# A change to a kernel

A Trainium2 kernel in raw Bass. Each change is traced through the code before it is run; then its result is given, and at the end why.

## The inputs

From the reference program:

~~~python
kernel_name = 'mk_dlrm_tower_d1_rec_r8_270b8a'
~~~

The reference program's inputs, by name, type and shape:

~~~text
dense_ctx: float32 [2048, 16]
ids: int32 [2048, 27]
tbl_0: float32 [12500, 128]
tbl_1: float32 [1250, 128]
tbl_2: float32 [1250, 128]
tbl_3: float32 [125000, 128]
tbl_4: float32 [1250, 128]
tbl_5: float32 [1000, 128]
tbl_6: float32 [12500, 128]
tbl_7: float32 [1250, 128]
tbl_8: float32 [1250, 128]
tbl_9: float32 [12500, 128]
tbl_10: float32 [1250, 128]
tbl_11: float32 [1000, 128]
tbl_12: float32 [12500, 128]
tbl_13: float32 [12500, 128]
tbl_14: float32 [1250, 128]
tbl_15: float32 [1000, 128]
tbl_16: float32 [12500, 128]
tbl_17: float32 [1000, 128]
tbl_18: float32 [1000, 128]
tbl_19: float32 [12500, 128]
tbl_20: float32 [1250, 128]
tbl_21: float32 [12500, 128]
tbl_22: float32 [1250, 128]
tbl_23: float32 [1250, 128]
tbl_24: float32 [1000, 128]
tbl_25: float32 [1000, 128]
tbl_26: float32 [1000, 128]
W_top1: float32 [367, 512]
b_top1: float32 [512]
W_top2: float32 [512, 256]
b_top2: float32 [256]
W_top3: float32 [256, 1]
~~~

## The kernel

This version passes the check below. Lines that stand in the diff are not repeated here, as marked.

~~~python
import numpy as np
# ... lines 2 to 9 stand in the diff
PICKED_ROWS = {5: 1000, 11: 1000, 15: 1000, 17: 1000, 18: 1000, 24: 1000, 25: 1000, 26: 1000, 1: 1250, 2: 1250}
PICKED = list(PICKED_ROWS)
GATHERED = [f for f in range(FEATURES) if f not in PICKED]
NP, NG = len(PICKED), len(GATHERED)
ORDER = GATHERED + PICKED
# ... lines 15 to 28 stand in the diff
ANCHORS = FEATURES // PARTS
PAIRS = ANCHORS * SHIFTS
DENSE_IN = [11, 5, 0]
PART_ROWS = [PAIRS + d for d in DENSE_IN]
H1, H2 = 512, 256
H1C, H2C = H1 // 128, H2 // 128
MLP = H1C + H2C + 1
PER_BANK = 4
BANKFULS = [GATHERED[a:a + PER_BANK] for a in range(0, NG, PER_BANK)]
NB = len(BANKFULS)
TRIPS = [(2 * u, 2 * u + 2) for u in range(UNITS - 1)] + [(TILES - 2, TILES - 1), (TILES - 1, TILES)]
WHOLE = UNITS - 1
ZT_TILES = 4
def first_layer_rows():
    rows = []
    dense = FEATURES * (FEATURES - 1) // 2
    for part in range(PARTS):
        for i in range(part * ANCHORS, (part + 1) * ANCHORS):
            for k in range(1, SHIFTS + 1):
                a, b = sorted((ORDER[i], ORDER[(i + k) % FEATURES]))
                rows.append(b * (b - 1) // 2 + a)
        rows += range(dense, dense + DENSE_IN[part])
        dense += DENSE_IN[part]
        rows += [-1] * (128 - PART_ROWS[part])
    return np.array(rows)
def row_numbers():
    return np.concatenate([n * np.arange(128)[:, None] + np.arange(n)[None, :] for n in CHUNKS], axis=1)
def build(nc, ids, picked_ids, tables, picked_tables, denseT, w1, b1, w2, b2, w3, ident_in, row_of_in, zeros_in, out):
    from contextlib import ExitStack
    import concourse.bass as bass
    from concourse import mybir
    from concourse.alu_op_type import AluOpType as ALU
    F32, F32R, I32, U32 = mybir.dt.float32, mybir.dt.float32r, mybir.dt.int32, mybir.dt.uint32
    ACT = mybir.ActivationFunctionType
    ctx = ExitStack()
    with ctx:
        def sb(name, shape, dt=F32):
            return ctx.enter_context(nc.sbuf_tensor(name, shape, dt))
        def pb(name, banks=1):
            return ctx.enter_context(nc.psum_tensor(name, [128, 512] if banks == 1 else [128, banks, 512], F32))
        def sem(name):
            return ctx.enter_context(nc.semaphore(name))
# ... lines 71 to 83 stand in the diff
        w1s = sb("w1s", [128, PARTS, H1])
        w2s = sb("w2s", [128, H1C, H2])
        w3s = sb("w3s", [128, H2C])
        b1s = sb("b1s", [128, H1C])
        b2s = sb("b2s", [128, H2C])
        h1 = sb("h1", [128, H1C, UNIT])
        h2 = sb("h2", [128, H2C, UNIT])
# ... lines 91 to 99 stand in the diff
        weights_loaded = sem("weights_loaded")
        table_loaded = [sem(f"table_loaded{k}") for k in range(NP)]
        ids_loaded = [sem(f"ids_loaded{k}") for k in range(ID_SLOTS)]
# ... lines 103 to 108 stand in the diff
        pairs_packed = sem("pairs_packed")
        zturn_filled, zT_copied = sem("zturn_filled"), sem("zT_copied")
# ... lines 111 to 136 stand in the diff
            for n in range(TILES):
                if n < 2:
                    pool.wait_ge(index_loaded[n], 16)
                for a, f in enumerate(GATHERED):
                    if n >= 2 and a % PER_BANK == 0:
                        pool.wait_ge(turned_filled, NB * (n - 2) + a // PER_BANK + 1)
                    pool.indirect_dma_start(
                        rows[:, n % 2, a, :], None, tables[f],
                        bass.IndirectOffsetOnAxis(ap=index[:, n, f:f + 1].bitcast(U32), axis=0),
                    ).then_inc(gathered[n % 2][a // PER_BANK], 16)
        @block.sync
# ... lines 148 to 158 stand in the diff
                    sp.wait_ge(layer_filled, MLP * (u - 2) + H1C)
                at = 0
                for part, d in enumerate(DENSE_IN):
                    if d:
                        sp.dma_start(zT[PAIRS:PAIRS + d, part, u % 2 * UNIT:(u % 2 + 1) * UNIT],
                                     denseT[at:at + d, u * UNIT:(u + 1) * UNIT]).then_inc(dense_loaded[u % 2], 16)
                        at += d
            def store_y(trip):
                t0, t1 = TRIPS[trip]
                sp.wait_ge(layer_copied, MLP * (trip + 1))
                sp.dma_start(out[t0 * TILE:t1 * TILE, :].rearrange("b o -> o b"),
                             ys[:, trip % 2, 0:(t1 - t0) * TILE]).then_inc(y_stored[trip % 2], 16)
# ... lines 171 to 185 stand in the diff
            sp.dma_start(w3s[:, :], w3).then_inc(weights_loaded, 16)
            sp.dma_start(b1s[:, :], b1).then_inc(weights_loaded, 16)
            sp.dma_start(b2s[:, :], b2).then_inc(weights_loaded, 16)
            for part in range(1, PARTS):
                r = PART_ROWS[part]
# ... lines 191 to 205 stand in the diff
        @block.scalar
        def _(act):
            act.dma_start(row_of[:, :], row_of_in).then_inc(row_of_loaded, 16)
            act.dma_start(ident[:, :], ident_in).then_inc(ident_loaded, 16)
            def split_high(k):
# ... lines 211 to 243 stand in the diff
                if n >= 1:
                    act.wait_ge(zturn_filled, n)
                flat = pairs[:, :, :].rearrange("p j i -> p (j i)")
                by_anchor = bass.AP(flat.tensor, flat.offset + GROUP,
                                    [list(flat.ap[0]), [GROUP + 1, FEATURES], [GROUP, SHIFTS]])
                nc.scalar.copy(packed[:, :, :], by_anchor).then_inc(pairs_packed, 1)
# ... lines 250 to 259 stand in the diff
                bank, n = layer_place(trip, m)
                if m < H1C:
                    op = nc.scalar.activation(h1[:, m, 0:n], bank[:, 0:n], ACT.Relu, bias=b1s[:, m:m + 1])
                elif m < H1C + H2C:
                    op = nc.scalar.activation(h2[:, m - H1C, 0:n], bank[:, 0:n], ACT.Relu,
                                              bias=b2s[:, m - H1C:m - H1C + 1])
                else:
                    if trip >= 2:
                        act.wait_ge(y_stored[trip % 2], 16 * (trip // 2))
                    op = nc.scalar.copy(ys[:, trip % 2, 0:n], bank[0:1, 0:n])
# ... lines 270 to 336 stand in the diff
            for m in range(H1C, MLP):
                copy_layer(WHOLE, m)
            copy_turned(n, 3)
            copy_turned(n, 4)
            pack(n)
            copy_zT(n)
            for m in range(MLP):
                copy_layer(WHOLE + 1, m)
        @block.vector
        def _(dve):
# ... lines 347 to 364 stand in the diff
                nc.vector.tensor_tensor(lo[:, part], raw_of(k), hi[:, part].bitcast(F32),
                                        ALU.subtract).then_inc(lo_split, 1)
            def regroup(n):
                dve.wait_ge(dots_filled, 2 * (n + 1))
                if n >= 1:
                    dve.wait_ge(pairs_packed, n)
                by_pair = dots[:, :, 0:HALF * FEATURES].rearrange("p h (q j) -> p j h q", q=HALF)
# ... lines 372 to 388 stand in the diff
                pe.wait_ge(gathered[n % 2][j], 16 * len(BANKFULS[j]) * (n // 2 + 1))
                if NB * n + j >= 2:
                    pe.wait_ge(turned_copied, NB * n + j - 1)
                for c in range(len(BANKFULS[j])):
                    op = nc.tensor.transpose(turned[(NB * n + j) % 2][:, c * TILE:(c + 1) * TILE],
                                             rows[:, n % 2, j * PER_BANK + c, :], ident[:, :])
                op.then_inc(turned_filled, 1)
# ... lines 396 to 415 stand in the diff
                if h == 0:
                    pe.wait_ge(turned_copied, NB * (n + 1))
                    pe.wait_ge(picked_placed, n + 1)
                    if n == 0:
                        pe.wait_ge(dots_cleared, 1)
                    else:
                        pe.wait_ge(dots_regrouped, n)
                for q in range(HALF):
# ... lines 424 to 439 stand in the diff
                if m == 0:
                    pe.wait_ge(zT_copied, t1)
                    pe.wait_ge(dense_loaded[min(trip, WHOLE) % 2], 32 * (min(trip, WHOLE) // 2 + 1))
                bank, n = layer_place(trip, m)
                result = MLP * trip + m
# ... lines 445 to 455 stand in the diff
                elif m < H1C + H2C:
                    a = (m - H1C) * 128
                    terms = [(w2s[:, c, a:a + 128], h1[:, c, 0:n]) for c in range(H1C)]
                else:
                    terms = [(w3s[:, c:c + 1], h2[:, c, 0:n]) for c in range(H2C)]
                to = bank[0:128 if m < MLP - 1 else 1, 0:n]
# ... lines 462 to 515 stand in the diff
            for m in range(H1C, MLP):
                dense_layer(WHOLE, m)
            turn_rows(n, 3)
            turn_rows(n, 4)
            dot_products(n, 0)
            dot_products(n, 1)
            turn_pairs(n)
            for m in range(MLP):
                dense_layer(WHOLE + 1, m)
def kernel(**inputs):
    import concourse.bacc as bacc
    from concourse import mybir
    from concourse.bass_utils import run_bass_kernel_spmd
    nc = bacc.Bacc("TRN2", target_bir_lowering=False, num_devices=1)
    ids = np.ascontiguousarray(inputs["ids"])
    w1 = np.asarray(inputs["W_top1"])
    w1 = np.concatenate([w1, np.zeros((1, H1), w1.dtype)])
    arrays = {
        "ids": ids,
        "picked_ids": np.ascontiguousarray(ids.T[PICKED]),
        "denseT": np.ascontiguousarray(np.asarray(inputs["dense_ctx"]).T),
        "w1": np.ascontiguousarray(w1[first_layer_rows()]),
        "b1": np.ascontiguousarray(np.asarray(inputs["b_top1"]).reshape(H1C, 128).T),
        "w2": np.ascontiguousarray(inputs["W_top2"]),
        "b2": np.ascontiguousarray(np.asarray(inputs["b_top2"]).reshape(H2C, 128).T),
        "w3": np.ascontiguousarray(np.asarray(inputs["W_top3"]).reshape(H2C, 128).T),
        "ident_in": np.eye(128, dtype=np.float32),
        "row_of_in": row_numbers().astype(np.float32),
        "zeros_in": np.zeros((128 - PAIRS, ZT_TILES * TILE), np.float32),
    }
    for f in GATHERED:
        arrays[f"tbl_{f}"] = np.ascontiguousarray(inputs[f"tbl_{f}"])
    for f, n in zip(PICKED, CHUNKS):
        padded = np.zeros((128 * n, DIM), np.float32)
        padded[:PICKED_ROWS[f]] = np.asarray(inputs[f"tbl_{f}"])
        arrays[f"picked_{f}"] = padded.reshape(128, n * DIM)
    aps = {n: nc.dram_tensor(f"in_{n}", a.shape, mybir.dt.from_np(a.dtype), kind="ExternalInput").ap()
           for n, a in arrays.items()}
    tables = {f: aps.pop(f"tbl_{f}") for f in GATHERED}
    picked_tables = [aps.pop(f"picked_{f}") for f in PICKED]
    out = nc.dram_tensor("out_y", [SAMPLES, 1], mybir.dt.float32, kind="ExternalOutput").ap()
    build(nc, tables=tables, picked_tables=picked_tables, out=out, **aps)
    result = run_bass_kernel_spmd(nc, [{f"in_{n}": a for n, a in arrays.items()}], core_ids=[0])
    return result.results[0]["out_y"]
~~~

## The check

Each version is built for the chip and then run in the instruction-level simulator with its race detector on. The run must end, and the outputs must be finite and agree with the reference within bounds. A version can fail by a data race, a semaphore race, a deadlock, NaN or inf, wrong values, a read of memory that it has not written, or a refusal by the build. The simulator fills memory that was never written with NaN and refuses most reads of bytes that still belong to an earlier tile.

## Change 1, to the kernel above

~~~diff
--- before.py
+++ after.py
@@ -2,8 +2,10 @@
 SAMPLES, DIM, FEATURES, DENSE = 2048, 128, 27, 16
 TILE = 128
 TILES = SAMPLES // TILE
-UNIT_TILES = 2
-UNIT = UNIT_TILES * TILE
+SLAB_TILES = 4
+SLAB = SLAB_TILES * TILE
+SLABS = SAMPLES // SLAB
+UNIT = 2 * TILE
 UNITS = SAMPLES // UNIT
 GROUPS, GROUP = 4, 32
 HALF = GROUP // 2
@@ -15,14 +17,17 @@
 CHUNKS = [-(-PICKED_ROWS[f] // 128) for f in PICKED]
 FIRST = [sum(CHUNKS[:k]) for k in range(NP)]
 ALL = sum(CHUNKS)
-BUNCHES = 2
-BUNCH = max(CHUNKS) // BUNCHES
-PER_TILE = NP * BUNCHES // UNIT_TILES
-EARLY = NP // 2 * BUNCHES
-BEFORE_DOTS = 4
+BUNCH = 2
+SLAB_BUNCHES = ALL // BUNCH
+PICKS = {0: (0, 0, 0, 0, 0, 4), 1: (3, 3, 3, 2, 2, 0), 2: (3, 3, 3, 2, 2, 0), 3: (3, 3, 2, 2, 2, 0)}
+for tile in range(SLAB_TILES, TILES - SLAB_TILES):
+    PICKS[tile] = (3 if tile % 2 else 2, 2, 2, 2, 2, 0)
+for tile in range(TILES - SLAB_TILES, TILES):
+    PICKS[tile] = (0, 0, 0, 0, 0, 0)
 RING = 3
-ID_SLOTS = 4
+ID_SLOTS = 2
 RAW = 4
+TURN_EARLY = 6
 SHIFTS = (FEATURES - 1) // 2
 WRAPPED = FEATURES + SHIFTS
 PARTS = 3
@@ -71,13 +76,13 @@
         ident = sb("ident", [128, 128])
         row_of = sb("row_of", [128, ALL])
         index = sb("index", [128, TILES, FEATURES], I32)
-        ids_of = sb("ids_of", [128, ID_SLOTS, UNIT], I32)
+        ids_of = sb("ids_of", [128, ID_SLOTS, SLAB], I32)
         rows = sb("rows", [128, 2, NG, DIM])
         hi = sb("hi", [128, ALL * DIM], F32R)
         lo = sb("lo", [128, ALL * DIM], F32R)
-        onehot = sb("onehot", [128, RING, BUNCH, UNIT], F32R)
-        pickedT = sb("pickedT", [128, 2, NP, UNIT])
-        eT = sb("eT", [128, 2, TILE, FEATURES])
+        onehot = sb("onehot", [128, RING, BUNCH, SLAB], F32R)
+        pickedT = sb("pickedT", [128, 2, NP, SLAB])
+        eT = sb("eT", [128, TILE, FEATURES])
         pairs = sb("pairs", [128, WRAPPED, GROUP])
         packed = sb("packed", [128, FEATURES, SHIFTS])
         zT = sb("zT", [128, PARTS, ZT_TILES * TILE])
@@ -91,9 +96,9 @@
         ys = sb("ys", [1, 2, UNIT])
         turned = [pb(f"turned{k}") for k in range(2)]
         dots = pb("dots", 2)
-        pick = [pb(f"pick{k}") for k in range(2)]
+        idb = [pb(f"idb{k}") for k in range(2)]
+        pick = pb("pick")
         layer = pb("layer")
-        zturn = pb("zturn")
         index_loaded = [sem("index_loaded_first"), sem("index_loaded_rest")]
         gathered = [[sem(f"gathered{k}_{j}") for j in range(NB)] for k in range(2)]
         ident_loaded, row_of_loaded = sem("ident_loaded"), sem("row_of_loaded")
@@ -103,6 +108,7 @@
         hi_split, lo_split = sem("hi_split"), sem("lo_split")
         dots_cleared = sem("dots_cleared")
         turned_filled, turned_copied = sem("turned_filled"), sem("turned_copied")
+        ids_copied = sem("ids_copied")
         onehot_ready, onehot_used = sem("onehot_ready"), sem("onehot_used")
         pick_copied, picked_placed = sem("pick_copied"), sem("picked_placed")
         dots_filled, dots_regrouped = sem("dots_filled"), sem("dots_regrouped")
@@ -111,26 +117,31 @@
         dense_loaded = [sem(f"dense_loaded{k}") for k in range(2)]
         layer_filled, layer_copied = sem("layer_filled"), sem("layer_copied")
         y_stored, table_in = [sem(f"y_stored{k}") for k in range(2)], sem("table_in")
-        raw_halves = [pickedT[:, 1, :, :].rearrange("p f b -> p (f b)"), eT[:, 1, :, :].rearrange("p b f -> p (b f)")]
+        raw = pickedT[:, 1, :, :].rearrange("p f b -> p (f b)")
         def raw_of(k):
-            half, at = raw_halves[k % RAW // 2], k % 2 * max(CHUNKS) * DIM
-            return half[:, at:at + CHUNKS[k] * DIM]
+            at = k % RAW * max(CHUNKS) * DIM
+            return raw[:, at:at + CHUNKS[k] * DIM]
         def chunks_of(k):
             return slice(FIRST[k] * DIM, (FIRST[k] + CHUNKS[k]) * DIM)
+        FEATURE_OF = [k for k in range(NP) for _ in range(CHUNKS[k] // BUNCH)]
         def bunch(i):
-            u, k, part = i // (NP * BUNCHES), i // BUNCHES % NP, i % BUNCHES
-            n = CHUNKS[k] // BUNCHES
-            return u, k, range(FIRST[k] + part * n, FIRST[k] + (part + 1) * n)
-        def trip_of_unit(u):
-            return u if u < WHOLE else len(TRIPS) - 1
+            s, c = i // SLAB_BUNCHES, i % SLAB_BUNCHES * BUNCH
+            return s, FEATURE_OF[i % SLAB_BUNCHES], range(c, c + BUNCH)
+        def bunches_to(i):
+            s, k = i // NP, i % NP
+            return s * SLAB_BUNCHES + FIRST[k] // BUNCH
         def zT_columns(trip):
             t0, t1 = TRIPS[trip]
             return slice(t0 % ZT_TILES * TILE, (t0 % ZT_TILES + t1 - t0) * TILE)
         def layer_place(trip, m):
             t0, t1 = TRIPS[trip]
-            bank = layer if trip < WHOLE else [layer, pick[0], pick[1]][(MLP * (trip - WHOLE) + m) % 3]
+            bank = layer if trip < WHOLE else [layer, pick, idb[0], idb[1]][(MLP * (trip - WHOLE) + m) % 4]
             return bank, (t1 - t0) * TILE
-        BUNCHES_IN_ALL = UNITS * NP * BUNCHES
+        def results_before(n):
+            if n == TILES - 1:
+                return MLP * (WHOLE + 1)
+            return max(0, MLP * ((n + 1) // 2 - 1) + (0 if n % 2 else H1C))
+        BUNCHES_IN_ALL = SLABS * SLAB_BUNCHES
         block = ctx.enter_context(nc.Block())
         @block.gpsimd
         def _(pool):
@@ -148,11 +159,11 @@
         def _(sp):
             by_tile = ids.rearrange("(n p) f -> p n f", p=TILE)
             def load_ids(i):
-                u, k = i // NP, i % NP
+                s, k = i // NP, i % NP
                 if i >= ID_SLOTS:
-                    sp.wait_ge(onehot_ready, BUNCHES * (i - ID_SLOTS + 1))
+                    sp.wait_ge(ids_copied, i - ID_SLOTS + 1)
                 sp.dma_start(ids_of[:, i % ID_SLOTS, :],
-                             picked_ids[k:k + 1, u * UNIT:(u + 1) * UNIT].partition_broadcast(128)
+                             picked_ids[k:k + 1, s * SLAB:(s + 1) * SLAB].partition_broadcast(128)
                              .rearrange("p o b -> p (o b)")).then_inc(ids_loaded[i % ID_SLOTS], 16)
             def load_dense(u):
                 if u >= 2:
@@ -171,15 +182,14 @@
             sp.dma_start(index[:, 0, :], by_tile[:, 0, :]).then_inc(index_loaded[0], 16)
             load_ids(0)
             sp.dma_start(raw_of(0), picked_tables[0]).then_inc(table_loaded[0], 16)
+            load_ids(1)
             sp.dma_start(index[:, 1:TILES, :], by_tile[:, 1:TILES, :]).then_inc(index_loaded[1], 16)
             for k in range(1, NP):
-                if k < ID_SLOTS:
-                    load_ids(k)
-                elif k - 1 >= ID_SLOTS:
-                    load_ids(k - 1)
                 if k >= RAW:
                     sp.wait_ge(lo_split, k - RAW + 1)
                 sp.dma_start(raw_of(k), picked_tables[k]).then_inc(table_loaded[k], 16)
+                if k >= 3:
+                    load_ids(k - 1)
             load_ids(NP - 1)
             sp.dma_start(w1s[:, :, :], w1.rearrange("(a r) n -> r a n", a=PARTS)).then_inc(weights_loaded, 16)
             sp.dma_start(w2s[:, :, :], w2.rearrange("(c p) n -> p c n", p=128)).then_inc(weights_loaded, 16)
@@ -191,15 +201,17 @@
                 sp.dma_start(zT[r:128, part, :], zeros_in[0:128 - r, :]).then_inc(weights_loaded, 16)
             load_dense(0)
             load_dense(1)
-            for u in range(1, UNITS):
+            for s in range(1, SLABS):
                 for k in range(NP):
-                    load_ids(u * NP + k)
-                    if k == NP // 2:
+                    load_ids(s * NP + k)
+                    if k in (2, 7):
+                        u = 2 * (s - 1) + k // 5
                         if u >= 2:
+                            store_y(u - 2)
                             load_dense(u)
-                        if u >= 3:
-                            store_y(u - 3)
-            for trip in range(UNITS - 3, len(TRIPS)):
+            load_dense(6)
+            load_dense(7)
+            for trip in range(UNITS - 4, len(TRIPS)):
                 store_y(trip)
             for k in range(2):
                 sp.wait_ge(y_stored[k], 16 * len(range(k, len(TRIPS), 2)))
@@ -211,33 +223,37 @@
                 act.wait_ge(table_loaded[k], 16)
                 nc.scalar.copy(hi[:, chunks_of(k)], raw_of(k)).then_inc(hi_split, 1)
             def copy_turned(n, j):
-                if j == 0 and n >= 2:
-                    act.wait_ge(dots_filled, 2 * (n - 1))
-                if j == 0 and n == 1:
-                    act.wait_ge(lo_split, NP)
+                if j == 0 and n >= 1:
+                    act.wait_ge(dots_filled, 2 * n)
                 act.wait_ge(turned_filled, NB * n + j + 1)
                 a, fs = j * PER_BANK, len(BANKFULS[j])
-                nc.scalar.copy(eT[:, n % 2, :, a:a + fs],
+                nc.scalar.copy(eT[:, :, a:a + fs],
                                turned[(NB * n + j) % 2][:, 0:fs * TILE].rearrange("p (f b) -> p b f", f=fs))\
                   .then_inc(turned_copied, 1)
+            def copy_ids(i):
+                if i < SLABS * NP:
+                    act.wait_ge(ids_loaded[i % ID_SLOTS], 16 * (i // ID_SLOTS + 1))
+                    if i >= 2:
+                        act.wait_ge(onehot_ready, bunches_to(i - 1))
+                    nc.scalar.copy(idb[i % 2][:, :], ids_of[:, i % ID_SLOTS, :]).then_inc(ids_copied, 1)
             picks_seen = [0]
             def copy_picks(count):
                 for i in range(picks_seen[0], picks_seen[0] + count):
-                    u, k, _ = bunch(i)
-                    if i % BUNCHES == BUNCHES - 1:
-                        if u >= 2 and k == 0:
-                            act.wait_ge(picked_placed, UNIT_TILES * (u - 1))
+                    s, k, chunks = bunch(i)
+                    if chunks.stop == FIRST[k] + CHUNKS[k]:
+                        copy_ids(s * NP + k + 2)
+                        if s >= 2 and k == 0:
+                            act.wait_ge(picked_placed, SLAB_TILES * (s - 1))
                         act.wait_ge(onehot_used, i + 1)
-                        nc.scalar.copy(pickedT[:, u % 2, k, :], pick[(u * NP + k) % 2][:, 0:UNIT])\
-                          .then_inc(pick_copied, 1)
+                        nc.scalar.copy(pickedT[:, s % 2, k, :], pick[:, :]).then_inc(pick_copied, 1)
                 picks_seen[0] += count
             def place_picked(n):
-                u, t = n // UNIT_TILES, n % UNIT_TILES
-                if n >= 2:
-                    act.wait_ge(dots_filled, 2 * (n - 1))
-                act.wait_ge(pick_copied, NP * (u + 1))
-                nc.scalar.copy(eT[:, n % 2, :, NG:FEATURES],
-                               pickedT[:, u % 2, :, t * TILE:(t + 1) * TILE].rearrange("p f b -> p b f"))\
+                s, t = n // SLAB_TILES, n % SLAB_TILES
+                if n >= 1:
+                    act.wait_ge(dots_filled, 2 * n)
+                act.wait_ge(pick_copied, NP * (s + 1))
+                nc.scalar.copy(eT[:, :, NG:FEATURES],
+                               pickedT[:, s % 2, :, t * TILE:(t + 1) * TILE].rearrange("p f b -> p b f"))\
                   .then_inc(picked_placed, 1)
             def pack(n):
                 act.wait_ge(dots_regrouped, n + 1)
@@ -250,10 +266,10 @@
             def copy_zT(n):
                 act.wait_ge(zturn_filled, n + 1)
                 if n >= ZT_TILES:
-                    act.wait_ge(layer_filled, MLP * (n // UNIT_TILES - 2) + H1C)
+                    act.wait_ge(layer_filled, MLP * (n // 2 - 2) + H1C)
                 at = n % ZT_TILES * TILE
                 nc.scalar.copy(zT[0:PAIRS, :, at:at + TILE],
-                               zturn[0:PAIRS, 0:PARTS * TILE].rearrange("p (a b) -> p a b", a=PARTS))\
+                               layer[0:PAIRS, 0:PARTS * TILE].rearrange("p (a b) -> p a b", a=PARTS))\
                   .then_inc(zT_copied, 1)
             def copy_layer(trip, m):
                 act.wait_ge(layer_filled, MLP * trip + m + 1)
@@ -270,67 +286,52 @@
                 op.then_inc(layer_copied, 1)
             act.wait_ge(dots_cleared, 1)
             nc.scalar.copy(ys[:, 0, 0:1], dots[0:1, 0, 0:1]).then_inc(table_in, 1)
-            for k in range(NP // 2):
-                split_high(k)
-                if k > 0:
-                    copy_picks(BUNCHES)
-            copy_picks(BUNCHES)
-            split_high(NP // 2)
-            split_high(NP // 2 + 1)
-            for n in range(TILES - 1):
+            copy_ids(0)
+            copy_ids(1)
+            split_high(0)
+            split_high(1)
+            for k in range(NP):
+                if k + 2 < NP:
+                    split_high(k + 2)
+                copy_picks(CHUNKS[k] // BUNCH)
+                if k == TURN_EARLY:
+                    for j in range(NB):
+                        copy_turned(0, j)
+            act.wait_ge(weights_loaded, 16 * (PARTS + 4))
+            place_picked(0)
+            copy_picks(PICKS[0][5])
+            for n in range(1, TILES - 1):
                 u = n // 2 - 1
                 copy_turned(n, 0)
-                copy_picks(2)
-                if n % 2 == 1 and u >= 0:
-                    copy_layer(u, 1)
-                elif u >= 1:
-                    copy_layer(u - 1, 5)
+                place_picked(n)
+                copy_picks(PICKS[n][0])
+                if n % 2 and u >= 0:
+                    copy_layer(u, 3)
                 copy_turned(n, 1)
-                if n == 0:
-                    split_high(NP // 2 + 2)
-                copy_picks(2)
-                if n % 2 == 1 and u >= 0:
-                    copy_layer(u, 2)
-                elif u >= 1:
-                    copy_layer(u - 1, 6)
+                pack(n - 1)
+                copy_picks(PICKS[n][1])
+                copy_zT(n - 1)
                 copy_turned(n, 2)
-                if n == 0:
-                    split_high(NP // 2 + 3)
-                copy_picks(2)
-                if n % 2 == 1 and u >= 0:
-                    copy_layer(u, 3)
+                copy_picks(PICKS[n][2])
+                if u >= 0:
+                    copy_layer(u, 4 if n % 2 else 0)
                 copy_turned(n, 3)
-                if n == 0:
-                    split_high(NP // 2 + 4)
-                else:
-                    pack(n - 1)
-                copy_picks(2)
-                if n == 0:
-                    act.wait_ge(weights_loaded, 16 * (PARTS + 4))
-                else:
-                    copy_zT(n - 1)
-                if n % 2 == 1:
-                    place_picked(n)
-                    if u >= 0:
-                        copy_layer(u, 4)
+                copy_picks(PICKS[n][3])
+                if u >= 0:
+                    copy_layer(u, 5 if n % 2 else 1)
                 copy_turned(n, 4)
-                copy_picks(2)
-                if n % 2 == 0:
-                    place_picked(n)
-                    if u >= 0:
-                        copy_layer(u, 0)
+                copy_picks(PICKS[n][4])
+                if u >= 0:
+                    copy_layer(u, 6 if n % 2 else 2)
             n, u = TILES - 1, WHOLE - 1
             copy_turned(n, 0)
-            copy_layer(u, 1)
-            copy_layer(u, 2)
             place_picked(n)
             copy_layer(u, 3)
-            copy_layer(u, 4)
-            copy_turned(n, 1)
             pack(n - 1)
             copy_zT(n - 1)
-            for m in range(5, MLP):
+            for m in range(H1C, MLP):
                 copy_layer(u, m)
+            copy_turned(n, 1)
             for m in range(H1C):
                 copy_layer(WHOLE, m)
             copy_turned(n, 2)
@@ -347,18 +348,16 @@
             nc.vector.memset(dots[:, :, :], 0.0).then_inc(dots_cleared, 1)
             dve.wait_ge(row_of_loaded, 16)
             def one_hots(i):
-                u, k, chunks = bunch(i)
-                n = len(chunks)
-                at = u * NP + k
-                if i % BUNCHES == 0:
-                    dve.wait_ge(ids_loaded[at % ID_SLOTS], 16 * (at // ID_SLOTS + 1))
+                s, k, chunks = bunch(i)
+                at = s * NP + k
+                if chunks.start == FIRST[k]:
+                    dve.wait_ge(ids_copied, at + 1)
                 if i >= RING:
                     dve.wait_ge(onehot_used, i - RING + 1)
-                nc.vector.tensor_tensor(
-                    onehot[:, i % RING, 0:n, :],
-                    ids_of[:, at % ID_SLOTS, :].unsqueeze(1).to_broadcast([128, n, UNIT]),
-                    row_of[:, chunks.start:chunks.stop].unsqueeze(2).to_broadcast([128, n, UNIT]),
-                    ALU.is_equal).then_inc(onehot_ready, 1)
+                for c, chunk in enumerate(chunks):
+                    op = nc.vector.tensor_scalar(onehot[:, i % RING, c, :], idb[at % 2][:, :],
+                                                 row_of[:, chunk:chunk + 1], None, ALU.is_equal)
+                op.then_inc(onehot_ready, 1)
             def split_low(k):
                 dve.wait_ge(hi_split, k + 1)
                 part = chunks_of(k)
@@ -372,17 +371,21 @@
                 nc.vector.transpose(pairs[:, 0:FEATURES, :].rearrange("p j (h q) -> p j h q", h=2), by_pair)
                 nc.vector.transpose(pairs[:, FEATURES:WRAPPED, :].rearrange("p j (h q) -> p j h q", h=2),
                                     by_pair[:, 0:SHIFTS, :, :]).then_inc(dots_regrouped, 1)
+            at = 0
             for k in range(NP):
-                for part in range(BUNCHES):
-                    one_hots(k * BUNCHES + part)
-                split_low(k)
-            at = NP * BUNCHES
+                for part in range(CHUNKS[k] // BUNCH):
+                    one_hots(at)
+                    at += 1
+                    if part == 0:
+                        split_low(k)
+            used = SLAB_BUNCHES
             for n in range(TILES):
-                upto = min(EARLY + PER_TILE * (n + 1) + BEFORE_DOTS + RING - 1, BUNCHES_IN_ALL)
-                while at < upto:
+                used += sum(PICKS[n][0:5])
+                while at < min(used + RING - 1, BUNCHES_IN_ALL):
                     one_hots(at)
                     at += 1
                 regroup(n)
+                used += PICKS[n][5]
         @block.tensor
         def _(pe):
             def turn_rows(n, j):
@@ -396,20 +399,19 @@
             picks_done = [0]
             def picks(count):
                 for i in range(picks_done[0], picks_done[0] + count):
-                    u, k, chunks = bunch(i)
-                    at = u * NP + k
-                    bank = pick[at % 2]
-                    if i % BUNCHES == 0 and at >= 2:
-                        pe.wait_ge(pick_copied, at - 1)
-                    if u == 0 and i % BUNCHES == 0:
-                        pe.wait_ge(lo_split, k + 1)
+                    s, k, chunks = bunch(i)
+                    if chunks.start == FIRST[k]:
+                        if s > 0 or k > 0:
+                            pe.wait_ge(pick_copied, s * NP + k)
+                        if s == 0:
+                            pe.wait_ge(lo_split, k + 1)
                     pe.wait_ge(onehot_ready, i + 1)
                     for c, chunk in enumerate(chunks):
                         part = slice(chunk * DIM, (chunk + 1) * DIM)
                         first = chunk == FIRST[k]
                         last = chunk == FIRST[k] + CHUNKS[k] - 1
-                        nc.tensor.matmul(bank[:, 0:UNIT], hi[:, part], onehot[:, i % RING, c, :], start=first, stop=False)
-                        op = nc.tensor.matmul(bank[:, 0:UNIT], lo[:, part], onehot[:, i % RING, c, :], start=False, stop=last)
+                        nc.tensor.matmul(pick[:, :], hi[:, part], onehot[:, i % RING, c, :], start=first, stop=False)
+                        op = nc.tensor.matmul(pick[:, :], lo[:, part], onehot[:, i % RING, c, :], start=False, stop=last)
                     op.then_inc(onehot_used, 1)
                 picks_done[0] += count
             def dot_products(n, h):
@@ -424,16 +426,18 @@
                     for g in range(GROUPS):
                         b = g * GROUP + h * HALF + q
                         op = nc.tensor.matmul(dots[g * 32:g * 32 + FEATURES, h, q * FEATURES:(q + 1) * FEATURES],
-                                              eT[:, n % 2, b, :], eT[:, n % 2, b, :], start=True, stop=True,
+                                              eT[:, b, :], eT[:, b, :], start=True, stop=True,
                                               tile_position=(0, 32 * g))
                 op.then_inc(dots_filled, 1)
             def turn_pairs(n):
                 pe.wait_ge(pairs_packed, n + 1)
                 if n >= 1:
                     pe.wait_ge(zT_copied, n)
+                if results_before(n) > 0:
+                    pe.wait_ge(layer_copied, results_before(n))
                 for part in range(PARTS):
                     src = packed[:, part * ANCHORS:(part + 1) * ANCHORS, :].rearrange("p i k -> p (i k)")
-                    op = nc.tensor.transpose(zturn[0:PAIRS, part * TILE:(part + 1) * TILE], src, ident[:, :])
+                    op = nc.tensor.transpose(layer[0:PAIRS, part * TILE:(part + 1) * TILE], src, ident[:, :])
                 op.then_inc(zturn_filled, 1)
             def dense_layer(trip, m):
                 t0, t1 = TRIPS[trip]
@@ -445,11 +449,14 @@
                 if trip < WHOLE:
                     if result > 0:
                         pe.wait_ge(layer_copied, result)
+                    if m == H1C:
+                        pe.wait_ge(zT_copied, t1 + 1)
                 else:
                     before = 0 if m < H1C else H1C if m < H1C + H2C else H1C + H2C
-                    pe.wait_ge(layer_copied, max(MLP * trip + before, result - 2, MLP * WHOLE))
+                    pe.wait_ge(layer_copied, max(MLP * trip + before, result - 3, MLP * WHOLE))
                     if result == MLP * WHOLE:
-                        pe.wait_ge(pick_copied, UNITS * NP)
+                        pe.wait_ge(pick_copied, SLABS * NP)
+                        pe.wait_ge(onehot_ready, BUNCHES_IN_ALL)
                 cols = zT_columns(trip)
                 if m < H1C:
                     terms = [(w1s[:, p, m * 128:(m + 1) * 128], zT[:, p, cols]) for p in range(PARTS)]
@@ -462,54 +469,46 @@
                 for i, (w, x) in enumerate(terms):
                     op = nc.tensor.matmul(to, w, x, start=i == 0, stop=i == len(terms) - 1)
                 op.then_inc(layer_filled, 1)
-            picks(EARLY)
             pe.wait_ge(ident_loaded, 16)
-            for n in range(TILES - 1):
+            for k in range(NP):
+                picks(CHUNKS[k] // BUNCH)
+                if k == TURN_EARLY:
+                    for j in range(NB):
+                        turn_rows(0, j)
+            pe.wait_ge(weights_loaded, 16 * (PARTS + 4))
+            dot_products(0, 0)
+            dot_products(0, 1)
+            picks(PICKS[0][5])
+            for n in range(1, TILES - 1):
                 u = n // 2 - 1
                 turn_rows(n, 0)
-                picks(2)
-                if n % 2 == 1 and u >= 0:
-                    dense_layer(u, 1)
-                elif u >= 1:
-                    dense_layer(u - 1, 5)
+                picks(PICKS[n][0])
+                if n % 2 and u >= 0:
+                    dense_layer(u, 3)
                 turn_rows(n, 1)
-                if n >= 1:
-                    dot_products(n - 1, 0)
-                picks(2)
-                if n % 2 == 1 and u >= 0:
-                    dense_layer(u, 2)
-                elif u >= 1:
-                    dense_layer(u - 1, 6)
+                picks(PICKS[n][1])
+                turn_pairs(n - 1)
                 turn_rows(n, 2)
-                if n >= 1:
-                    dot_products(n - 1, 1)
-                picks(2)
-                if n % 2 == 1 and u >= 0:
-                    dense_layer(u, 3)
+                picks(PICKS[n][2])
+                if u >= 0:
+                    dense_layer(u, 4 if n % 2 else 0)
                 turn_rows(n, 3)
-                picks(2)
-                if n == 0:
-                    pe.wait_ge(weights_loaded, 16 * (PARTS + 4))
-                else:
-                    turn_pairs(n - 1)
-                if n % 2 == 1 and u >= 0:
-                    dense_layer(u, 4)
+                picks(PICKS[n][3])
+                if u >= 0:
+                    dense_layer(u, 5 if n % 2 else 1)
                 turn_rows(n, 4)
-                picks(2)
-                if n % 2 == 0 and u >= 0:
-                    dense_layer(u, 0)
+                picks(PICKS[n][4])
+                if u >= 0:
+                    dense_layer(u, 6 if n % 2 else 2)
+                dot_products(n, 0)
+                dot_products(n, 1)
             n, u = TILES - 1, WHOLE - 1
             turn_rows(n, 0)
-            dense_layer(u, 1)
-            dense_layer(u, 2)
-            dot_products(n - 1, 0)
-            dot_products(n - 1, 1)
             dense_layer(u, 3)
-            dense_layer(u, 4)
+            turn_pairs(n - 1)
+            for m in range(H1C, MLP):
+                dense_layer(u, m)
             turn_rows(n, 1)
-            turn_pairs(n - 1)
-            for m in range(5, MLP):
-                dense_layer(u, m)
             for m in range(H1C):
                 dense_layer(WHOLE, m)
             turn_rows(n, 2)
~~~

### Trace

**Step 1, the hunks in order.**
- Constants: UNIT stays 256. SLAB=512 and SLABS=4 are new, with BUNCH=2, SLAB_BUNCHES, PICKS, ID_SLOTS 2 and TURN_EARLY 6.
- SBUF: `ids_of`, `onehot` and `pickedT` are slab wide; `eT` is single.
- PSUM: `idb` x2 is new, `pick` shrinks to one bank, `zturn` disappears into `layer`.
- Semaphore `ids_copied` is new.
- Helpers `raw_of`, `bunch`, `bunches_to`, `layer_place` and `results_before` change.
- SP: load and store order. ACT: `copy_ids`, `copy_picks`, `place_picked` and the main loop. DVE: `tensor_scalar` one-hots and `used`. PE: picks on one bank, dots in the same iteration, transposes into `layer`.

**Step 2, counts.** PICKED_ROWS has ten entries, so NP=10, NG=17, NB=5 and MLP=7. CHUNKS is eight 8s and two 10s, ALL=84, SLAB_BUNCHES=42. The prologue picks 42. Tile 0 adds 4, tiles 1-3 add 13+13+12, which makes 84. Tiles 4-7 add 10+11+10+11=42 and tiles 8-11 the same, so 168 = BUNCHES_IN_ALL. Each slab ends before its first tile (4, 8, 12). All CHUNKS are even, so no bunch crosses a feature.

**Step 3, space.** Bytes per partition: ident 512, row_of 336, index 1728, ids_of 4096, rows 17408, hi 43008, lo 43008, onehot 12288, pickedT 40960, eT 13824, pairs 5120, packed 1404, zT 6144, w1s 6144, w2s 4096, small weights 32, h1 4096, h2 2048, ys 2048. The sum is 208300. The Trainium skill's SBUF page gives about 208 KiB usable, so about 4500 bytes remain, more than alignment needs. PSUM: turned 2, dots 2, idb 2, pick 1, layer 1 = 8 banks.

**Step 4, operands.** `nc.scalar.copy(idb[i % 2][:, :], ids_of...)` writes fp32 to PSUM, a 4-byte write as the PSUM page requires. Ids below 1250 are exact. `tensor_scalar` takes one PSUM input, an fp32 [128,1] scalar, and writes F32R. Matmuls have N=512, one bank. `row_of` column `chunk` matches FIRST[k]+c. Operands are legal.

**Step 5, raw tables in pickedT.** Four slots of 1280 make 5120 = 10*512, an exact fit. Could slab 1's `pickedT[:, 1, 0]` overwrite a raw slot still being read? ACT waits `onehot_used` 46. PE waited `lo_split` 10 during slab 0, and `split_low` waited `hi_split`. Both readers are done. Table k waits `lo_split` k-3, which covers slot k-4.

**Step 6, ids path.** `load_ids(i)` waits `ids_copied` i-1, so copy i-2 has left the slot. `copy_ids(i)` waits `onehot_ready` of `bunches_to(i - 1)`, which is every bunch through feature i-2, the last reader of that `idb` bank. For i=2 that is 4; for i=10 it is 37; for i=11 it is 42. DVE waits `ids_copied, at + 1`. No collision on `idb`.

Could DVE starve? `one_hots` at feature `at`'s start needs `onehot_used` up to start-2, so PE is already inside feature at-1. That needed `pick_copied`, which ACT gives only after `copy_ids(at)`. No cycle.

**Step 7, prologue.** DVE does one_hots(0), split_low(0), one_hots 1-3; bunch 3 waits `onehot_used` 1 and PE has `lo_split` 1. ACT's `copy_ids(2)` needs `load_ids(2)`, issued at SP k=3 with only `ids_copied` 1 needed. `split_high(k+2)` needs table k+2, gated by `lo_split` k-1, already reached. `copy_ids(10)` at k=8 needs `load_ids(10)`, which follows the weight DMAs and waits `ids_copied` 9, from k=6. `turn_rows(0, j)` on PE after feature 6 is matched by ACT's `copy_turned(0, j)` at the same place.

**Step 8, tile 0 and 1.** DVE: used=42, bunches 42 and 43, then regroup(0) waits `dots_filled` 2. PE issues the dots before picks(4), so this is met. Then used=46+13=59 and bunches run to 60; bunch 60 needs `onehot_used` 58, and PE reaches 59 before dots(1). ACT's `pack(0)` waits regroup(0), which is free.

**Step 9, single eT.** `copy_turned(n, 0)` and `place_picked(n)` both wait `dots_filled, 2 * n`, after both halves read eT. `dot_products(n, 0)` waits `turned_copied` 5(n+1), `picked_placed` n+1 and `dots_regrouped` n. Slab reuse waits `picked_placed` 4 for s=2 and 8 for s=3, which match tiles 0-3 and 4-7.

**Step 10, `layer` shared by transposes and dense results.** Does each writer wait the last reader? `results_before(2)`=4: results (0,0..3) precede turn_pairs(2) in iteration 3. `results_before(3)`=7, `(4)`=11, `(14)`=46 also equal the results issued. After turn_pairs on an even iteration comes m=0, with `zT_copied, t1` = n. On an odd one comes m=4, with `zT_copied, t1 + 1` = n. For u=6 that is 15, copy_zT(14). These close the bank in both directions.

**Step 11, the last trips.** Four banks rotate, and `result - 3` covers the copy of result-4. Result 49 waits `layer_copied` 49, `pick_copied` 40 and `onehot_ready` 168, so `pick` and both `idb` are free. turn_pairs(15) waits 56, all of trip 7. Trip 8 waits `zT_copied` 16. ACT's tail order matches PE's.

**Step 12, SP blocking.** After load_ids(22), store_y(0) waits `layer_copied` 7, the end of iteration 3 (84 bunches). load_ids(23) is needed only at bunch 92. store_y(1) after load_ids(27) waits 14 (bunch 105); load_ids(28) is needed at 112. store_y(2) waits 21 (126); load_ids(33) is needed at 134. store_y(3) waits 28 (147); load_ids(38) is needed at 154. load_dense(7) waits 39, reached in iteration 13, before copy_layer(6,6) needs store_y(4). Slots for ys and the dense rows keep their waits, and load_dense(u) precedes trip u. No cycle.

**Step 13, zT, h1, h2.** copy_zT(n) waits 7*(n//2-2)+4, the L1 results of tile n-4's trip; n=4 needs 4, met in iteration 5. dense(u,4) waits `layer_copied` 7u+4, so h1 is full. copy_layer(u,0) follows dense(u-1,5) through `layer_filled`.

**Step 14, weighing.** No fault emerged. The riskiest new access is the transpose into `layer`, closed by `pe.wait_ge(layer_copied, results_before(n))` together with `pe.wait_ge(zT_copied, t1 + 1)`. Residual doubt is the tight SBUF total and the SP interleave. The forecast is a pass.

Verdict before the run: it passes the check (chance of passing: 88 in 100).

### Result

The version passed the check. It also gave the right result on a Trainium2 chip.

## Why change 1 passed

A near version deadlocked:

~~~text
DeadlockException: Deadlock detected!
simulate(): machine quiescent with 11 timeline(s) still parked — deadlock:
  Core 0: PE waits for DVE, DVE waits for PE.
  Core 0: PE is stuck at I-2392 (EventSemaphore, just before kernel.py:412): lo_split (Sem128) is 0 and must be >= 1. DVE I-1775 (TensorTensor, kernel.py:364) would add 1, but comes 2 instructions after I-1772, where DVE is stuck; 9 more instructions would add to it.
  Core 0: DVE is stuck at I-1772 (TensorScalarPtr, kernel.py:358): onehot_used (Sem134) is 0 and must be >= 1. PE I-2396 (Matmult, kernel.py:413) would add 1, but comes 4 instructions after I-2392, where PE is stuck; 167 more instructions would add to it.
[cut]
~~~

From that version to this one:

~~~diff
--- before.py
+++ after.py
@@ -374,8 +374,9 @@
             at = 0
             for k in range(NP):
-                for _ in range(CHUNKS[k] // BUNCH):
+                for part in range(CHUNKS[k] // BUNCH):
                     one_hots(at)
                     at += 1
-                split_low(k)
+                    if part == 0:
+                        split_low(k)
             used = SLAB_BUNCHES
             for n in range(TILES):
~~~

The place most easily broken is feature 0 on DVE. `CHUNKS[0]` is 8 and `BUNCH` is 2, so the feature has four bunches, while `RING` is 3. `one_hots(3)` therefore waits for `onehot_used` 1. PE gives that increment only after `pe.wait_ge(lo_split, k + 1)`, which is 1 for k=0. DVE runs its own stream in order, so `split_low(0)` must come before bunch 3. `if part == 0:` puts it right after bunch 0.

In the near version `split_low(k)` stood after the whole inner loop. Its message shows both halves: DVE is stuck at a TensorScalarPtr on `onehot_used` 0, needing 1, and PE is stuck on `lo_split` 0, needing 1. The increment of `lo_split` stands behind DVE's stuck instruction. The kernel before the change was safe with the late split because `BUNCHES` was 2, fewer than the three ring slots.

For later features, the first bunch i waits for `onehot_used` i-2. That concerns feature k-1, whose low part is already split, so `split_low(k)` is reached. The rule comes from the code and the message.

The trace in hindsight. The forecast was right. Step 7 decided it: "DVE does one_hots(0), split_low(0), one_hots 1-3", with bunch 3 waiting for `onehot_used` 1 and PE already holding `lo_split` 1. That is the cycle the near version fell into. The recounts agree: 84 chunks, 168 bunches, 208300 bytes with about 4500 left, and `results_before` 4, 7, 11 and 46. Step 11's "ACT's tail order matches PE's" is borne out by the printed lines, in the diff and in the kernel together. The pass settles the doubts about the SBUF total and the SP interleave in the simulator, and the right result on the chip agrees.

To carry over. When a change raises the number of ring entries an engine fills per group, compare it with the ring depth. Any signal of the producer's own that the consumer needs before its first release must be issued before the producer's first wait on the ring.
